# A change to a kernel

A Trainium2 kernel in Tile for eight cores. Each change is traced through the code before it is run; then its result is given, and at the end why.

## The inputs

From the reference program:

~~~python
kernel_name = 'mk_adj_resnorm_d1_adj_1024_4cbaf3'
_drawn_inputs = setup_float32
def setup_float32(seed: int = 0):
    np.random.seed(seed)
    _w = jnp.asarray
    def _rec_inputs():
        import jax
        import jax.numpy as jnp
        _gk = jax.random.key(0)
        x = -0.0002928 + 1 * jax.random.normal(jax.random.fold_in(_gk, 1), (4096, 1024), jnp.float32)
        _w = (1.0 + jnp.arange(4096, dtype=jnp.float32)) ** -0.5
        _w = _w / _w.mean()
        _pij = jnp.clip(0.0078125 * _w[:, None] * _w[None, :], 0.0, 1.0)
        _a = jax.random.uniform(jax.random.fold_in(_gk, 2), (4096, 4096)) < _pij
        _af = _a.astype(jnp.float32)
        adj = _af
        return x, adj
    x, adj = _rec_inputs()
    def _L0_gnn_setup():
        import jax, jax.numpy as jnp
        import numpy as np
        N = 4096
        D_IN = 1024
        H = 16
        DH = D_IN // H
        ALPHA = 0.2
        MASK_VAL = -65500.0
        key = jax.random.key(0)
        ks = jax.random.split(key, 7)
        x = jax.random.normal(ks[0], (N, D_IN), dtype=jnp.float32)
        adj = jax.random.randint(ks[1], (N, N), 0, 2).astype(jnp.float32)
        s = 1.0 / np.sqrt(D_IN)
        W_seq = jax.random.normal(ks[2], (D_IN, D_IN), dtype=jnp.float32) * s
        a1 = jax.random.normal(ks[3], (DH,), dtype=jnp.float32) / np.sqrt(DH)
        a2 = jax.random.normal(ks[4], (DH,), dtype=jnp.float32) / np.sqrt(DH)
        W_out = jax.random.normal(ks[5], (D_IN, D_IN), dtype=jnp.float32) * s
        b_out = jax.random.normal(ks[6], (D_IN,), dtype=jnp.float32) * 0.01
        return {'x': x, 'adj': adj, 'W_seq': W_seq, 'a1': a1, 'a2': a2, 'W_out': W_out, 'b_out': b_out}
    _L0_gnn_all = _L0_gnn_setup()
    _L0_gnn_in = {k: v for k, v in _L0_gnn_all.items() if k in ('W_seq', 'a1', 'a2', 'W_out', 'b_out', )}
    del _L0_gnn_all
    return {
        "x": x,
        "adj": adj,
        "L0_gnn_W_seq": _L0_gnn_in["W_seq"],
        "L0_gnn_a1": _L0_gnn_in["a1"],
        "L0_gnn_a2": _L0_gnn_in["a2"],
        "L0_gnn_W_out": _L0_gnn_in["W_out"],
        "L0_gnn_b_out": _L0_gnn_in["b_out"],
    }
def setup_float32(seed=0):
    import zlib
    import numpy as np
    out = dict(_drawn_inputs(seed))
    spreads = {}
    factors = {'L0_gnn_b_out': 6.155}
    for name, (base, spread) in spreads.items():
        noise = np.random.default_rng([zlib.crc32(name.encode()), seed]).standard_normal(out[name].shape)
        drawn = base * np.exp(spread * noise) if base else spread * noise
        out[name] = jnp.asarray(drawn.astype(out[name].dtype))
    for name, factor in factors.items():
        out[name] = (out[name] * factor).astype(out[name].dtype)
    return out
def setup_inputs():
    return {k: jnp.asarray(v).astype(jnp.bfloat16) for k, v in setup_float32(0).items()}
~~~

## The kernel

This version passes the check below.

~~~python
from contextlib import ExitStack
from concourse import bass, mybir
from concourse import replica_groups as RG
from concourse.libnrt import PhysicalAddress, get_dma_mask_from_physical
from concourse.masks import make_identity
A = mybir.ActivationFunctionType
O = mybir.AluOpType
AX = mybir.AxisListType
BF = mybir.dt.bfloat16
F32 = mybir.dt.float32
P = 128
H = 16
DH = 64
E1 = 65
NG = 4
HG = H // NG
VW = HG * E1
GW = 4 * (VW + HG) + 2 * (VW + HG) + 2
SCORE_LIMIT = 30.0
DEN_LIMIT = 1e-3
def input_shard_spec():
    return {"adj": (("core_a", "core_b", "hbm"), None)}
def kernel(tc, ins, outs):
    nc = tc.nc
    x, adj = ins["x"], ins["adj"]
    wseq, wout = ins["L0_gnn_W_seq"], ins["L0_gnn_W_out"]
    a1, a2, bout = ins["L0_gnn_a1"], ins["L0_gnn_a2"], ins["L0_gnn_b_out"]
    out = outs[0]
    groups = [list(range(8))]
    es = ExitStack()
    with es:
        keep = es.enter_context(tc.sbuf_pool(name="keep", bufs=1))
        ident = keep.tile([P, P], BF, name="ident")
        make_identity(nc, ident[:])
        ones = keep.tile([1, P], BF, name="ones")
        mh = keep.tile([P, 1], F32, name="mh")
        nc.vector.memset(mh[:], -0.5)
        chk = keep.tile([P, 16], F32, name="chk")
        flag = keep.tile([1, 1], mybir.dt.int32, name="flag")
        bo = keep.tile([1, 1024], BF, name="bo")
        R16 = keep.tile([P, 4, H], BF, name="R16")
        sk = keep.tile([P, 4, H, 2], F32, name="sk")
        Bf = keep.tile([P, 4, H], F32, name="Bf")
        Bp = keep.tile([P, 2, H], F32, name="Bp")
        abd = keep.tile([P, 2, 2], BF, name="abd")
        Wa = keep.tile([P, NG, 8, 16], BF, name="Wa")
        hidT = keep.tile([P, 8, 512], BF, name="hidT")
        adjD = keep.tile([P, 4, 5, 512], BF, name="adjD")
        adjX = keep.tile([P, 4, 3, 512], BF, name="adjX")
        An = keep.tile([P, 4, 4, 3, P], BF, name="An")
        Vs = [keep.tile([P, 8, GW], BF, name=f"V{g}") for g in range(NG)]
        Vf = [v[:].rearrange("p r f -> p (r f)") for v in Vs]
        W = Vf[3][:, 0:8192].rearrange("p (g k c) -> p g k c", g=NG, k=8)
        stg = [Vf[3][:, 8192:10752]] + [Vf[2][:, i * 2560:(i + 1) * 2560] for i in range(3)]
        stg = [v.rearrange("p (t j c) -> p t j c", t=4, j=5) for v in stg]
        xs = Vf[2][:, 7680:11776].rearrange("p (t c) -> p t c", t=4)
        rpool = es.enter_context(tc.sbuf_pool(name="rpool", bufs=3))
        body = ExitStack()
        prem = body.enter_context(tc.sbuf_pool(name="prem", bufs=1))
        work = body.enter_context(tc.sbuf_pool(name="work", bufs=4, reuse_waits="tile"))
        xw = body.enter_context(tc.sbuf_pool(name="xw", bufs=6, reuse_waits="tile"))
        small = body.enter_context(tc.sbuf_pool(name="small", bufs=2))
        psA = body.enter_context(tc.psum_pool(name="psA", bufs=2, reuse_waits="tile"))
        psX = body.enter_context(tc.psum_pool(name="psX", bufs=6, reuse_waits="tile"))
        def bank():
            px = psX.tile([P, 512], F32, name="px")
            return px[:]
        def bbank():
            return bank().bitcast(BF).rearrange("p (k c) -> p k c", k=8)
        nc.vector.memset(ones[:], 1.0)
        def vviews(g):
            full = Vs[g][:]
            V = full[:, :, 0:4 * VW].rearrange("p r (t h e) -> p r t h e", t=4, e=E1)
            o = 4 * VW
            C = full[:, :, o:o + 4 * HG].rearrange("p r (t h) -> p r t h", t=4)
            o += 4 * HG
            nC = full[:, :, o:o + 2 * HG].rearrange("p r (t h) -> p r t h", t=2)
            o += 2 * HG
            Vp = full[:, :, o:o + 2 * VW].rearrange("p r (t h e) -> p r t h e", t=2, e=E1)
            return V, C, nC, Vp
        def make_R(h):
            pr = bank()
            for t in range(4):
                nc.tensor.matmul(pr[:, t * P:(t + 1) * P], R16[:, t, h:h + 1].broadcast_to([P, P]), ident[:], start=True, stop=True)
            rb = rpool.tile([P, 512], BF, name="rb")
            nc.scalar.copy(rb[:], pr[:])
            return rb
        with body:
            xT = hidT
            adjDf = adjD[:].rearrange("p q j i -> p (q j i)")
            xsf = Vf[2][:, 7680:11776]
            WT = [v.rearrange("p (c k) -> p c k", c=2) for v in (adjDf[:, 7680:9728], xsf[:, 0:2048], xsf[:, 2048:4096], xsf[:, 0:2048])]
            wv = wseq.rearrange("(k p) c -> p k c", p=P)
            nc.vector.memset(abd[:], 0.0)
            pid = nc.sync.partition_id()
            nc.scalar.dma_start(out=W[:, 0], in_=wv[:, :, 0:256])
            for w, aw in ((0, a1), (1, a2)):
                for hh in range(2):
                    nc.scalar.dma_start(out=abd[hh * DH:(hh + 1) * DH, hh, w:w + 1], in_=aw[:, None])
            for t in range(0, 4, 2):
                nc.sync.dma_start(out=xs[:, t:t + 2, :], in_=x[bass.ds(pid * 512 + t * P, 2 * P), :].rearrange("(t p) c -> p t c", p=P))
            adv = adj.rearrange("(t p) (q c) -> p t q c", p=P, q=4)
            def load_adj(q, after=None):
                st = stg[q]
                for dst, lo, hi in ((An[:, :, q, 0:2, :].rearrange("p t j c -> p t (j c)"), 0, 256),
                                    (st[:, :, 0:2, :].rearrange("p t j c -> p t (j c)"), 256, 512),
                                    (An[:, :, q, 2, :], 512, 640),
                                    (st[:, :, 2:5, :].rearrange("p t j c -> p t (j c)"), 640, 1024)):
                    d = nc.sync.dma_start(out=dst, in_=adv[:, :, q, lo:hi])
                    if after is not None:
                        tc.add_manual_dep(d.ins, after.ins.name, mybir.DependencyInfo(mybir.DependencyClass.Sync, mybir.DependencyReason.DATA), reason="bulk load behind the first exchange")
            for q in range(2):
                load_adj(q)
            nc.sync.dma_start(out=W[:, 1], in_=wv[:, :, 256:512])
            flip = [1]
            def pcopy(dst, src):
                flip[0] ^= 1
                if flip[0]:
                    nc.scalar.copy(dst, src)
                else:
                    nc.vector.tensor_copy(dst, src)
            def W_T(g):
                for c2 in range(2):
                    pt = bbank()
                    for k in range(8):
                        nc.tensor.transpose(pt[:, k, :], W[:, g, k, c2 * P:(c2 + 1) * P], ident[:])
                    pcopy(WT[g][:, c2, :].rearrange("p (k j) -> p k j", k=8), pt)
            def W_a(g):
                psw = bank()[:, 0:64].rearrange("p (k c j) -> p k c j", k=8, c=2)
                for c2 in range(2):
                    for k in range(8):
                        nc.tensor.matmul(psw[:, k, c2, :], WT[g][:, c2, k * P:(k + 1) * P], abd[:].rearrange("p a b -> p (a b)"), start=True, stop=True)
                pw = psw.rearrange("p k c j -> p k (c j)")
                nc.vector.tensor_copy(Wa[:, g, :, 0:8], pw)
                nc.vector.tensor_tensor(Wa[:, g, :, 8:16], pw, Wa[:, g, :, 0:8], op=O.subtract)
            def scores(g):
                pssc = bank()[:, 0:64].rearrange("p (t c) -> p t c", t=4)
                for t in range(4):
                    for k in range(8):
                        nc.tensor.matmul(pssc[:, t], xT[:, k, t * P:(t + 1) * P], Wa[:, g, k, :], start=(k == 0), stop=(k == 7))
                hs = slice(g * HG, (g + 1) * HG)
                lo = small.tile([P, 4, 8], F32, name="lo")
                nc.scalar.copy(lo[:], pssc[:, :, 8:16])
                nc.vector.tensor_tensor(sk[:, :, hs, :].rearrange("p t h w -> p t (h w)"), pssc[:, :, 0:8], lo[:], op=O.add)
                s1v = sk[:, :, hs, 0]
                s2v = sk[:, :, hs, 1]
                mine = prem.tile([P, GW], BF, name=f"mine{g}")
                Vm = mine[:, 0:4 * VW].rearrange("p (t h e) -> p t h e", t=4, e=E1)
                o = 4 * VW
                Cm = mine[:, o:o + 4 * HG].rearrange("p (t h) -> p t h", t=4)
                o += 4 * HG
                nCm = mine[:, o:o + 2 * HG].rearrange("p (t h) -> p t h", t=2)
                o += 2 * HG
                Vp = mine[:, o:o + 2 * VW].rearrange("p (t h e) -> p t h e", t=2, e=E1)
                nc.scalar.activation(Bf[:, :, hs], s2v, A.Exp)
                nc.scalar.activation(Bp[:, :, hs], s2v[:, 0:2], A.Exp, scale=0.2)
                nc.scalar.activation(Cm, s2v, A.Exp, scale=-0.8)
                nc.scalar.copy(Vm[:, :, :, DH], Bf[:, :, hs])
                nc.scalar.copy(Vp[:, :, :, DH], Bp[:, :, hs])
                nc.gpsimd.tensor_scalar(nCm, Cm[:, 0:2, :], -1.0, None, op0=O.mult)
                nc.scalar.activation(R16[:, :, hs], s1v, A.Exp, scale=0.8)
                nc.gpsimd.memset(mine[:, GW - 2:GW], 0.0)
                if g == NG - 1:
                    sq = small.tile([P, 2, 4 * H], F32, name="sq")
                    nc.vector.tensor_tensor(sq[:].rearrange("p w n -> p n w"), sk[:].rearrange("p t h w -> p (t h) w"), sk[:].rearrange("p t h w -> p (t h) w"), op=O.mult)
                    nc.vector.tensor_reduce(out=mine[:, GW - 2:GW - 1], in_=sq[:, 1, :], op=O.max, axis=AX.X)
                    nc.vector.tensor_reduce(out=chk[:, 8:9], in_=sq[:, 0, :], op=O.max, axis=AX.X)
                return mine, Vm, Vp, hs
            W_T(0)
            for t in range(4):
                pt = bbank()
                for k in range(8):
                    nc.tensor.transpose(pt[:, k, :], xs[:, t, k * P:(k + 1) * P], ident[:])
                pcopy(xT[:, :, t * P:(t + 1) * P], pt)
                if t == 2:
                    W_a(0)
            def adjT(q):
                st = stg[q]
                for dst, src, n in ((adjD[:, q, 0:2], st[:, :, 0:2, :], 2), (adjD[:, q, 2:4], st[:, :, 2:4, :], 2),
                                    (adjD[:, q, 4:5], st[:, :, 4:5, :], 1), (adjX[:, q, 0:2], An[:, :, q, 0:2, :], 2),
                                    (adjX[:, q, 2:3], An[:, :, q, 2:3, :], 1)):
                    pt = bbank().rearrange("p (a t) c -> p a t c", a=2)
                    for jj in range(n):
                        for t in range(4):
                            nc.tensor.transpose(pt[:, jj, t, :], src[:, t, jj, :], ident[:])
                    pcopy(dst.rearrange("p a (t i) -> p a t i", t=4), pt[:, 0:n])
            rbs = {}
            last = [None]
            def seqV(g):
                mine, Vm, Vp, hs = scores(g)
                for th in range(2):
                    ps = bank().rearrange("p (t h e) -> p t h e", t=2, e=DH)
                    for t2 in range(2):
                        t = th * 2 + t2
                        for k in range(8):
                            nc.tensor.matmul(
                                ps[:, t2].rearrange("p h e -> p (h e)"), xT[:, k, t * P:(t + 1) * P],
                                W[:, g, k, :], start=(k == 0), stop=(k == 7))
                    tsl = slice(th * 2, th * 2 + 2)
                    last[0] = nc.vector.tensor_tensor(
                        Vm[:, tsl, :, 0:DH], ps, Bf[:, tsl, hs, None].broadcast_to([P, 2, HG, DH]), op=O.mult)
                    if th == 0:
                        nc.vector.tensor_tensor(
                            Vp[:, :, :, 0:DH], ps, Bp[:, :, hs, None].broadcast_to([P, 2, HG, DH]), op=O.mult)
                return mine
            def send(cc, i, g, mine):
                return cc.remote_dma_broadcast_einops(Vs[g][:], mine[:], remote_sem=cc.sems[i], repeat="R p f -> S p R f")
            hids = [None]
            hd = {}
            DJ = ((1, 2, 3), (1, 3, 4), (0, 2, 0), (0, 3, 1), (1, 1, 2))
            XJ = ((0, 0), (0, 1), (1, 0))
            def start_head(h):
                rb = rbs[h] if h in rbs else make_R(h)
                dg = work.tile([P, 4, P], BF, name="dg")
                nc.vector.tensor_tensor(dg[:], rb[:].rearrange("p (t i) -> p t i", t=4), ident[:, None, :].broadcast_to([P, 4, P]), op=O.mult)
                hd[h] = {"rb": rb, "dg": dg, "n": 0, "late": [], "acc": None}
            def stage_a(h, q):
                g, hh = divmod(h, HG)
                V, C, nC, Vp = vviews(g)
                d = hd[h]
                rb, dg = d["rb"], d["dg"]
                xt = []
                for xi, (dr, t) in enumerate(XJ):
                    rm = bank()
                    for ib in range(4):
                        nc.tensor.matmul(rm[:, ib * P:(ib + 1) * P], An[:, ib, q, xi, :], dg[:, ib, :], start=True, stop=True)
                    Tx = xw.tile([P, 512], BF, name="Tx")
                    nc.scalar.activation(Tx[:], rm, A.Relu, bias=nC[:, 2 * q + dr, t, hh:hh + 1])
                    xt.append(Tx)
                T = work.tile([P, 5, 512], BF, name="T")
                for dr, t, s in DJ:
                    nc.vector.tensor_scalar(T[:, s, :], rb[:], C[:, 2 * q + dr, t, hh:hh + 1], None, op0=O.max)
                    if s == 4:
                        nc.gpsimd.tensor_tensor(T[:, 3:5], T[:, 3:5], adjD[:, q, 3:5], op=O.mult)
                nc.vector.tensor_tensor(T[:, 0:3], T[:, 0:3], adjD[:, q, 0:3], op=O.mult)
                d[q] = (xt, T)
            def stage_b(h, q):
                g, hh = divmod(h, HG)
                V, C, nC, Vp = vviews(g)
                d = hd[h]
                xt, T = d.pop(q)
                if d["acc"] is None:
                    d["acc"] = psA.tile([P, 4, E1], F32, name="acc")
                acc = d["acc"]
                def mm(stat, mov):
                    for ib in range(4):
                        n = d["n"]
                        d["n"] += 1
                        nc.tensor.matmul(acc[:, ib, :], stat[:, ib * P:(ib + 1) * P], mov, start=(n == 0), stop=(n == 175))
                for xi, (dr, t) in enumerate(XJ):
                    mm(adjX[:, q, xi, :], Vp[:, 2 * q + dr, t, hh, :])
                for a in d["late"]:
                    mm(*a)
                for xi, (dr, t) in enumerate(XJ):
                    mm(xt[xi][:], V[:, 2 * q + dr, t, hh, :])
                for dr, t, s in DJ[2:]:
                    mm(T[:, s, :], V[:, 2 * q + dr, t, hh, :])
                d["late"] = [(T[:, s, :], V[:, 2 * q + dr, t, hh, :]) for dr, t, s in DJ[0:2]]
                if q == 3 or (h < 2 and q == 1):
                    for a in d["late"]:
                        mm(*a)
                    d["late"] = []
            def finish_head(h):
                acc = hd.pop(h)["acc"]
                rec = work.tile([P, 4], F32, name="rec")
                nc.vector.reciprocal(rec[:], acc[:, :, DH])
                if h == 0:
                    nc.vector.tensor_scalar(chk[:, 9:13], rec[:], SCORE_LIMIT ** 2 * DEN_LIMIT, None, op0=O.mult)
                if h % 2 == 0:
                    hids[0] = work.tile([P, 4, 2, DH], BF, name="hid")
                hid = hids[0]
                for ib in range(4):
                    nc.scalar.activation(hid[:, ib, h % 2, :], acc[:, ib, 0:DH], A.Copy, scale=rec[:, ib:ib + 1])
            def pair_T(h):
                hid = hids[0]
                ph = bbank()
                for ib in range(4):
                    nc.tensor.transpose(ph[:, ib, :], hid[:, ib].rearrange("p a e -> p (a e)"), ident[:])
                nc.scalar.copy(hidT[:, h // 2, :], ph[:, 0:4].rearrange("p t i -> p (t i)"))
            with tc.collective(replica_groups=groups, shared_outs=[Vs[0][:]], sems=1) as cc:
                i0 = send(cc, 0, 0, seqV(0))
                cc.wait_inc(cc.sems[0], i0, acquire=[Vs[0][:]])
            for q in range(2, 4):
                load_adj(q, last[0])
            for g in (2, 3):
                d = nc.sync.dma_start(out=W[:, g], in_=wv[:, :, g * 256:(g + 1) * 256])
                tc.add_manual_dep(d.ins, last[0].ins.name, mybir.DependencyInfo(mybir.DependencyClass.Sync, mybir.DependencyReason.DATA), reason="bulk load behind the first exchange")
            adjT(0)
            rbs[0] = make_R(0)
            W_T(1)
            adjT(1)
            W_a(1)
            m1 = seqV(1)
            with tc.collective(replica_groups=groups, shared_outs=[Vs[1][:]], sems=1) as cc:
                i0 = send(cc, 0, 1, m1)
                cc.wait_inc(cc.sems[0], i0, acquire=[Vs[1][:]])
            wo = Vf[0][:, 0:8192].rearrange("p (k c) -> p k c", k=8)
            xs2 = Vf[0][:, 8192:12288].rearrange("p (t c) -> p t c", t=4)
            def load_tail():
                nc.sync.dma_start(out=bo[:], in_=bout[None, :])
                nc.sync.dma_start(out=wo, in_=wout.rearrange("(k p) c -> p k c", p=P))
                nc.sync.dma_start(out=xs2, in_=x[bass.ds(pid * 512, 512), :].rearrange("(t p) c -> p t c", p=P))
            def raise_flag():
                nc.vector.tensor_copy(chk[:, 0:8], Vs[NG - 1][:, :, GW - 2])
                c1 = small.tile([P, 1], F32, name="c1")
                cb = small.tile([P, 1], BF, name="cb")
                nc.vector.tensor_reduce(out=c1[:], in_=chk[:, 0:13], op=O.max, axis=AX.X)
                nc.vector.tensor_scalar(cb[:], c1[:], 1.0 / SCORE_LIMIT ** 2, 1e4, op0=O.mult, op1=O.min)
                pf = bank()
                nc.tensor.matmul(pf[0:1, 0:P], cb[:], ident[:], start=True, stop=True)
                fm = small.tile([1, 1], F32, name="fm")
                nc.vector.tensor_reduce(out=fm[:], in_=pf[0:1, 0:P], op=O.max, axis=AX.X)
                nc.vector.tensor_scalar(flag[:], fm[:], 1.0, None, op0=O.is_gt)
            def exact_attention():
                S2D = nc.dram_tensor("gat_s2", [H, 4096], F32).ap()
                SQD = nc.dram_tensor("gat_seq", [4096, 1024], BF).ap()
                S2b = Vf[1][:, 0:8192].bitcast(F32)
                arow = Vf[1][:, 8192:12288]
                Wf = Vf[2][:, 0:8192].rearrange("p (k c) -> p k c", k=8)
                uu = Vf[2][:, 0:8192].bitcast(F32)
                Pm = Vf[2][:, 8192:12288]
                madj = Vf[3][:, 0:8192].bitcast(F32)
                PT = Vf[3][:, 8192:12288].rearrange("p (j i) -> p j i", j=32)
                dflat = adjD[:].rearrange("p q j i -> p (q j i)")
                seqh = dflat[:, 0:2048].rearrange("p (j e) -> p j e", j=32)
                hidf = dflat[:, 2048:6144].rearrange("p (t c) -> p t c", t=4)
                xj = dflat[:, 6144:7168]
                xTj = dflat[:, 7168:8192].rearrange("p (k n) -> p k n", k=8)
                sqb = dflat[:, 8192:9216]
                xflat = adjX[:].rearrange("p q j i -> p (q j i)")
                tmp = xflat[:, 0:2048].bitcast(F32)
                av2 = xflat[:, 2048:2048 + DH]
                s2c = xflat[:, 2112:2144].bitcast(F32)
                nc.sync.dma_start(out=Wf, in_=wseq.rearrange("(k p) c -> p k c", p=P))
                nc.sync.dma_start(out=av2, in_=a2[None, :].broadcast_to([P, DH]))
                for jb in range(32):
                    rows = slice(jb * P, (jb + 1) * P)
                    nc.sync.dma_start(out=xj, in_=x[rows, :])
                    pt = bbank()
                    for k in range(8):
                        nc.tensor.transpose(pt[:, k, :], xj[:, k * P:(k + 1) * P], ident[:])
                    nc.vector.tensor_copy(xTj, pt)
                    for c in range(2):
                        cs = slice(c * 512, (c + 1) * 512)
                        ps = bank()
                        for k in range(8):
                            nc.tensor.matmul(ps, xTj[:, k, :], Wf[:, k, cs], start=(k == 0), stop=(k == 7))
                        nc.scalar.copy(sqb[:, cs], ps)
                        nc.vector.tensor_tensor(tmp[:, cs].rearrange("p (h e) -> p h e", e=DH), ps.rearrange("p (h e) -> p h e", e=DH), av2[:, None, :].broadcast_to([P, 8, DH]), op=O.mult)
                        nc.vector.tensor_reduce(out=s2c[:, c * 8:(c + 1) * 8], in_=tmp[:, cs].rearrange("p (h e) -> p h e", e=DH), op=O.add, axis=AX.X)
                    nc.sync.dma_start(out=SQD[rows, :], in_=sqb)
                    with nc.allow_non_contiguous_dma(reason="scores are stored transposed"):
                        nc.sync.dma_start(out=S2D[:, rows].rearrange("h j -> j h"), in_=s2c)
                sqv = SQD.rearrange("(j p) (h e) -> p j h e", p=P, e=DH)
                for ib in range(4):
                    nc.sync.dma_start(out=arow, in_=adj[ib * P:(ib + 1) * P, :])
                    nc.vector.tensor_scalar(madj, arow, -1.0, 65500.0, op0=O.add, op1=O.mult)
                    for h in range(H):
                        nc.sync.dma_start(out=S2b, in_=S2D[h:h + 1, :].broadcast_to([P, 4096]))
                        nc.sync.dma_start(out=seqh, in_=sqv[:, :, h, :])
                        nc.vector.tensor_scalar(uu, S2b, sk[:, ib, h, 0:1], None, op0=O.add)
                        nc.vector.scalar_tensor_tensor(uu, uu, 0.2, uu, op0=O.mult, op1=O.max)
                        nc.vector.tensor_tensor(uu, uu, madj, op=O.add)
                        mx = small.tile([P, 1], F32, name="mx")
                        dn = small.tile([P, 1], F32, name="dn")
                        nc.vector.tensor_reduce(out=mx[:], in_=uu, op=O.max, axis=AX.X)
                        nc.vector.tensor_scalar(mx[:], mx[:], -1.0, None, op0=O.mult)
                        nc.scalar.activation(Pm, uu, A.Exp, bias=mx[:], accum_out=dn[:])
                        nc.vector.reciprocal(dn[:], dn[:])
                        for j8 in range(4):
                            pt = bbank()
                            for j in range(8):
                                nc.tensor.transpose(pt[:, j, :], Pm[:, (j8 * 8 + j) * P:(j8 * 8 + j + 1) * P], ident[:])
                            nc.vector.tensor_copy(PT[:, j8 * 8:(j8 + 1) * 8, :], pt)
                        pa = bank()[:, 0:DH]
                        for j in range(32):
                            nc.tensor.matmul(pa, PT[:, j, :], seqh[:, j, :], start=(j == 0), stop=(j == 31))
                        nc.scalar.activation(hidf[:, ib, h * DH:(h + 1) * DH], pa, A.Copy, scale=dn[:])
                    pt = bbank()
                    for k in range(8):
                        nc.tensor.transpose(pt[:, k, :], hidf[:, ib, k * P:(k + 1) * P], ident[:])
                    nc.vector.tensor_copy(hidT[:, :, ib * P:(ib + 1) * P], pt)
                for po, cs in zip(pos0, CS):
                    nc.tensor.matmul(po, ones[:], bo[:, cs], start=True, stop=False)
                    po_mm(po, 0, cs, range(8))
            steps = [(0, 0), (0, 1), (1, 0), (1, 1), (0, 2), (0, 3), (1, 2), (1, 3)]
            steps += [(h, q) for h in range(2, H) for q in range(4)]
            start_head(0)
            stage_a(0, 0)
            start_head(1)
            ms = {}
            done = []
            for i, (h, q) in enumerate(steps):
                if i + 1 < len(steps):
                    stage_a(*steps[i + 1])
                for hf, at in list(done):
                    if at + 1 == i:
                        finish_head(hf)
                    if at + 3 == i:
                        if hf % 2:
                            pair_T(hf)
                        done.remove((hf, at))
                stage_b(h, q)
                if q == 1 and 0 < h < H - 1:
                    start_head(h + 1)
                if q == 3:
                    done.append((h, i))
                if (h, q) == (4, 1):
                    load_tail()
                if (h, q) == (12, 1):
                    raise_flag()
                if (h, q) == (13, 1):
                    unsafe = nc.values_load(flag[:])
                if i == 1:
                    adjT(2)
                if i == 2:
                    adjT(3)
                if i in (3, 5):
                    g = 2 if i == 3 else 3
                    W_T(g)
                    W_a(g)
                if i in (4, 6):
                    g = 2 if i == 4 else 3
                    ms[g] = seqV(g)
                    if g == 3:
                        with tc.collective(replica_groups=groups, shared_outs=[v[:] for v in Vs[2:4]], sems=2) as cc:
                            i0 = send(cc, 0, 2, ms[2])
                            i1 = send(cc, 1, 3, ms[3])
                            cc.wait_inc(cc.sems[0], i0, acquire=[Vs[2][:]])
                            cc.wait_inc(cc.sems[1], i1, acquire=[Vs[3][:]])
            def po_mm(po, ib, cs, ks):
                for k in ks:
                    nc.tensor.matmul(po, hidT[:, k, ib * P:(ib + 1) * P], wo[:, k, cs], start=False, stop=(k == 7))
            CS = (slice(0, 512), slice(512, 1024))
            pos0 = []
            for cs in CS:
                po = bank()
                nc.tensor.matmul(po, ones[:], bo[:, cs], start=True, stop=False)
                po_mm(po, 0, cs, range(7))
                pos0.append(po)
            acc = hd.pop(H - 1)["acc"]
            rec = work.tile([P, 4], F32, name="rec")
            nc.vector.reciprocal(rec[:], acc[:, :, DH])
            hid = hids[0]
            ph = bbank()
            for ib in range(4):
                hv = hid[:, ib, 1, :]
                if ib % 2:
                    nc.scalar.activation(hv, acc[:, ib, 0:DH], A.Copy, scale=rec[:, ib:ib + 1])
                else:
                    nc.vector.tensor_scalar(hv, acc[:, ib, 0:DH], rec[:, ib:ib + 1], None, op0=O.mult)
            for ib in range(4):
                nc.tensor.transpose(ph[:, ib, :], hid[:, ib].rearrange("p a e -> p (a e)"), ident[:])
                dst = hidT[:, H // 2 - 1, ib * P:(ib + 1) * P]
                if ib % 2:
                    nc.scalar.copy(dst, ph[:, ib, :])
                else:
                    nc.vector.tensor_copy(dst, ph[:, ib, :])
                if ib == 0:
                    for po, cs in zip(pos0, CS):
                        po_mm(po, 0, cs, (7,))
            with tc.If(unsafe, preferred_fallthrough_block=False):
                exact_attention()
            ob = adjX[:].rearrange("p q j i -> p (q j i)")[:, 0:4096].rearrange("p (t c) -> p t c", t=4)
            Gs = [Vf[g][:, 0:8192].rearrange("p (r c) -> p r c", r=8) for g in (1, 2, 3)]
            Gs.append(adjD[:].rearrange("p q j i -> p (q j i)")[:, 0:8192].rearrange("p (r c) -> p r c", r=8))
            z = [Vf[1][:, 8192 + 2048 * i:8192 + 2048 * (i + 1)].bitcast(F32) for i in range(2)]
            u = [Vf[2][:, 8192 + 2048 * i:8192 + 2048 * (i + 1)].bitcast(F32) for i in range(2)]
            ex = [adjX[:].rearrange("p q j i -> p (q j i)")[:, 4096 + 1024 * i:4096 + 1024 * (i + 1)] for i in range(2)]
            ov = out.rearrange("(r t p) c -> p r t c", p=P, t=4)
            cco = body.enter_context(tc.collective(replica_groups=groups, shared_outs=Gs, sems=6))
            for ib in range(4):
                zt = z[ib % 2]
                ut = u[ib % 2]
                et = ex[ib % 2]
                st = small.tile([P, 2, 6], F32, name="st")
                mv_ = small.tile([P, 2], F32, name="mv_")
                rs = small.tile([P, 1], F32, name="rs")
                nm = small.tile([P, 1], F32, name="nm")
                for c in range(2):
                    cs = CS[c]
                    if ib == 0:
                        po = pos0[c]
                    else:
                        po = bank()
                        nc.tensor.matmul(po, ones[:], bo[:, cs], start=True, stop=False)
                        po_mm(po, ib, cs, range(8))
                    nc.scalar.activation(et[:, cs], po, A.Exp)
                    relu_x = nc.vector.scalar_tensor_tensor(ut[:, cs], po, 0.0, xs2[:, ib, cs], op0=O.max, op1=O.add)
                    if ib == 1 and c == 0:
                        tc.add_manual_dep(relu_x.ins, first_done.ins.name, mybir.DependencyInfo(mybir.DependencyClass.NoSync, mybir.DependencyReason.DATA), reason="finish the first block of rows first")
                    nc.vector.scalar_tensor_tensor(zt[:, cs], et[:, cs], 1.0, ut[:, cs], op0=O.min, op1=O.add)
                    nc.vector.bn_stats(out=st[:, c, :], in_=zt[:, cs])
                nc.vector.bn_aggr(out=mv_[:], in_=st[:])
                sd = small.tile([P, 1], F32, name="sd")
                nc.vector.tensor_scalar(sd[:], mv_[:, 1:2], 1e-5, None, op0=O.add)
                nc.gpsimd.tensor_tensor(rs[:], sd[:], mh[:], op=O.pow)
                nc.vector.scalar_tensor_tensor(nm[:], mv_[:, 0:1], -1.0, rs[:], op0=O.mult, op1=O.mult)
                if ib == 0:
                    nc.scalar.activation(ob[:, ib, CS[0]], zt[:, CS[0]], A.Identity, scale=rs[:], bias=nm[:])
                    first_done = nc.vector.tensor_scalar(ob[:, ib, CS[1]], zt[:, CS[1]], rs[:], nm[:], op0=O.mult, op1=O.add)
                else:
                    nc.scalar.activation(ob[:, ib, :], zt[:], A.Identity, scale=rs[:], bias=nm[:])
                pieces = ((2 * ib, CS[0]), (2 * ib + 1, CS[1])) if ib < 2 else ((ib + 2, slice(0, 1024)),)
                for arm in tc.SwitchCoreId([mybir.EngineType.Pool, mybir.EngineType.SP], n=128):
                    rank = arm.logical % 8
                    base = arm.logical - rank
                    tgt = RG.logical_to_physical_core_id(base, arm.node_id_4)
                    pa = PhysicalAddress.from_phys(tgt, node_id=arm.node_id_4)
                    if rank == 0:
                        if ib == 0:
                            cco.wait_entry_barrier(synchronizes=Gs)
                        tot = 0
                        for r in range(1, 8):
                            src = RG.logical_to_physical_core_id(base + r, arm.node_id_4)
                            tot += get_dma_mask_from_physical(src, tgt).bit_count()
                        for si, cs in pieces:
                            cco.wait_inc(cco.sems[si], tot, acquire=[Gs[ib][:, :, cs]])
                        nc.sync.dma_start(out=ov[:, 0, ib, :], in_=ob[:, ib, :])
                        for si, cs in pieces:
                            for r in range(1, 8):
                                nc.sync.dma_start(out=ov[:, r, ib, cs], in_=Gs[ib][:, r, cs])
                    else:
                        mask = get_dma_mask_from_physical(arm.pa.phys, tgt)
                        for si, cs in pieces:
                            cco.remote_dma(Gs[ib][:, rank, cs], ob[:, ib, cs], remote_sem=cco.sems[si], pid=pa.pnc, routing_id=pa.rid, dma_engine_mask=mask)
~~~

## The check

Each version is built for the chip and then run in the instruction-level simulator with its race detector on. The run must end, and the outputs must be finite and agree with the reference within bounds. A version can fail by a data race, a semaphore race, a deadlock, NaN or inf, wrong values, a read of memory that it has not written, or a refusal by the build. The simulator fills memory that was never written with NaN and refuses most reads of bytes that still belong to an earlier tile. Tile gives a tile its slot at its first write; tiles of one tag take their slots in the order in which the code first writes them, while other ready work may be reordered; a deadlock over slots is found when the kernel is built. The race detector takes semaphore waits and drains, with what follows from them, as order. Queue order serves between TensorE's matmuls and transposes, except in the row-tile case below; on another engine it does not order a compute instruction's write after an earlier compute instruction's read, whatever the distance. It also counts as data races, when nothing orders them, two engines on one PSUM bank and 32-partition quadrant, reads included; two matmuls from different row tiles of one tiling mode into one bank and quadrant; and two Pool instructions in which different Q7 cores both read or both write the same 16 partitions, the cores being counted from each operand's start partition. A wait on an engine's compute instruction covers its earlier compute instructions. Most reads of SBUF or PSUM bytes last written under another tensor's name are refused, padding included.

## Change 1, to the kernel above

~~~diff
--- before.py
+++ after.py
@@ -313,7 +313,9 @@
                 nc.vector.tensor_scalar(flag[:], fm[:], 1.0, None, op0=O.is_gt)
             def exact_attention():
                 S2D = nc.dram_tensor("gat_s2", [H, 4096], F32).ap()
+                S1D = nc.dram_tensor("gat_s1", [4, H, P], F32).ap()
                 SQD = nc.dram_tensor("gat_seq", [4096, 1024], BF).ap()
+                HD = nc.dram_tensor("gat_hid", [512, 1024], BF).ap()
                 S2b = Vf[1][:, 0:8192].bitcast(F32)
                 arow = Vf[1][:, 8192:12288]
                 Wf = Vf[2][:, 0:8192].rearrange("p (k c) -> p k c", k=8)
@@ -327,15 +329,21 @@
                 xj = dflat[:, 6144:7168]
                 xTj = dflat[:, 7168:8192].rearrange("p (k n) -> p k n", k=8)
                 sqb = dflat[:, 8192:9216]
+                hh_ = dflat[:, 9216:9216 + DH]
                 xflat = adjX[:].rearrange("p q j i -> p (q j i)")
                 tmp = xflat[:, 0:2048].bitcast(F32)
                 av2 = xflat[:, 2048:2048 + DH]
                 s2c = xflat[:, 2112:2144].bitcast(F32)
+                s1c = xflat[:, 2144:2146].bitcast(F32)
+                mx = xflat[:, 2146:2148].bitcast(F32)
+                dn = xflat[:, 2148:2150].bitcast(F32)
                 nc.sync.dma_start(out=Wf, in_=wseq.rearrange("(k p) c -> p k c", p=P))
                 nc.sync.dma_start(out=av2, in_=a2[None, :].broadcast_to([P, DH]))
-                for jb in range(32):
-                    rows = slice(jb * P, (jb + 1) * P)
-                    nc.sync.dma_start(out=xj, in_=x[rows, :])
+                with nc.allow_non_contiguous_dma(reason="scores are stored transposed"):
+                    for t in range(4):
+                        nc.sync.dma_start(out=S1D[t].rearrange("h p -> p h"), in_=sk[:, t, :, 0])
+                with tc.For_i(0, 32) as jb:
+                    nc.sync.dma_start(out=xj, in_=x[bass.ds(jb * P, P), :])
                     pt = bbank()
                     for k in range(8):
                         nc.tensor.transpose(pt[:, k, :], xj[:, k * P:(k + 1) * P], ident[:])
@@ -348,25 +356,25 @@
                         nc.scalar.copy(sqb[:, cs], ps)
                         nc.vector.tensor_tensor(tmp[:, cs].rearrange("p (h e) -> p h e", e=DH), ps.rearrange("p (h e) -> p h e", e=DH), av2[:, None, :].broadcast_to([P, 8, DH]), op=O.mult)
                         nc.vector.tensor_reduce(out=s2c[:, c * 8:(c + 1) * 8], in_=tmp[:, cs].rearrange("p (h e) -> p h e", e=DH), op=O.add, axis=AX.X)
-                    nc.sync.dma_start(out=SQD[rows, :], in_=sqb)
+                    nc.sync.dma_start(out=SQD[bass.ds(jb * P, P), :], in_=sqb)
                     with nc.allow_non_contiguous_dma(reason="scores are stored transposed"):
-                        nc.sync.dma_start(out=S2D[:, rows].rearrange("h j -> j h"), in_=s2c)
+                        nc.sync.dma_start(out=S2D[:, bass.ds(jb * P, P)].rearrange("h j -> j h"), in_=s2c)
                 sqv = SQD.rearrange("(j p) (h e) -> p j h e", p=P, e=DH)
-                for ib in range(4):
-                    nc.sync.dma_start(out=arow, in_=adj[ib * P:(ib + 1) * P, :])
+                with tc.For_i(0, 4) as ib:
+                    nc.sync.dma_start(out=arow, in_=adj[bass.ds(ib * P, P), :])
                     nc.vector.tensor_scalar(madj, arow, -1.0, 65500.0, op0=O.add, op1=O.mult)
-                    for h in range(H):
-                        nc.sync.dma_start(out=S2b, in_=S2D[h:h + 1, :].broadcast_to([P, 4096]))
-                        nc.sync.dma_start(out=seqh, in_=sqv[:, :, h, :])
-                        nc.vector.tensor_scalar(uu, S2b, sk[:, ib, h, 0:1], None, op0=O.add)
+                    with tc.For_i(0, H) as h:
+                        nc.sync.dma_start(out=S2b, in_=S2D[bass.ds(h, 1), :].broadcast_to([P, 4096]))
+                        nc.sync.dma_start(out=seqh, in_=sqv[:, :, bass.ds(h, 1), :].rearrange("p j o e -> p (j o) e"))
+                        with nc.allow_non_contiguous_dma(reason="one score a partition"):
+                            nc.sync.dma_start(out=s1c, in_=S1D[bass.ds(ib, 1), bass.ds(h, 1), :].rearrange("a b p -> p (a b)"))
+                        nc.vector.tensor_scalar(uu, S2b, s1c, None, op0=O.add)
                         nc.vector.scalar_tensor_tensor(uu, uu, 0.2, uu, op0=O.mult, op1=O.max)
                         nc.vector.tensor_tensor(uu, uu, madj, op=O.add)
-                        mx = small.tile([P, 1], F32, name="mx")
-                        dn = small.tile([P, 1], F32, name="dn")
-                        nc.vector.tensor_reduce(out=mx[:], in_=uu, op=O.max, axis=AX.X)
-                        nc.vector.tensor_scalar(mx[:], mx[:], -1.0, None, op0=O.mult)
-                        nc.scalar.activation(Pm, uu, A.Exp, bias=mx[:], accum_out=dn[:])
-                        nc.vector.reciprocal(dn[:], dn[:])
+                        nc.vector.tensor_reduce(out=mx, in_=uu, op=O.max, axis=AX.X)
+                        nc.vector.tensor_scalar(mx, mx, -1.0, None, op0=O.mult)
+                        nc.scalar.activation(Pm, uu, A.Exp, bias=mx, accum_out=dn)
+                        nc.vector.reciprocal(dn, dn)
                         for j8 in range(4):
                             pt = bbank()
                             for j in range(8):
@@ -375,7 +383,10 @@
                         pa = bank()[:, 0:DH]
                         for j in range(32):
                             nc.tensor.matmul(pa, PT[:, j, :], seqh[:, j, :], start=(j == 0), stop=(j == 31))
-                        nc.scalar.activation(hidf[:, ib, h * DH:(h + 1) * DH], pa, A.Copy, scale=dn[:])
+                        nc.scalar.activation(hh_, pa, A.Copy, scale=dn)
+                        nc.sync.dma_start(out=HD[bass.ds(ib * P, P), bass.ds(h * DH, DH)], in_=hh_)
+                nc.sync.dma_start(out=hidf, in_=HD.rearrange("(t p) c -> p t c", p=P))
+                for ib in range(4):
                     pt = bbank()
                     for k in range(8):
                         nc.tensor.transpose(pt[:, k, :], hidf[:, ib, k * P:(k + 1) * P], ident[:])
~~~

### Trace

1. The diff, hunk by hunk.
 - Hunk 1 adds the DRAM tensors `S1D` [4, 16, 128] F32 and `HD` [512, 1024] BF.
 - Hunk 2 adds `hh_` at `dflat` 9216:9280. It adds `s1c`, `mx` and `dn` at `xflat` 2144:2150, four DMAs from `sk` to `S1D`, and a runtime loop `tc.For_i(0, 32) as jb` with an `x[bass.ds(jb * P, P), :]` load.
 - Hunk 3 makes the stores to `SQD` and `S2D` dynamic and turns the `ib` and `h` loops into nested `For_i`. Indexing of `S2D`, `sqv`, `S1D` and `adj` becomes dynamic, the per-partition scalar is now `s1c`, and the `small` tags `mx` and `dn` go.
 - Hunk 4 writes the head result to `hh_` and then `HD`, loads `hidf` from `HD`, and runs a static `ib` loop for the transposes.

2. Where does this code run? All of it is inside `with tc.If(unsafe, preferred_fallthrough_block=False)`. `unsafe` comes from `flag`, which is 1 when `fm` exceeds 1.0. `fm` is the largest of the squared scores and `rec*900*1e-3`, over 900. A score is x·W·a with W scaled by 1/32 and a by 1/8, so its spread is near 1. Even a value of 6 gives 36/900 = 0.04. For the denominator, the last rows have w near 0.5 and the mean row sum is about 0.0078·0.5·4096 = 16 neighbours, so `rec` stays far below the 1000 that would trip. Expected `flag` is 0 and the body is skipped. The build must still accept the body, and the skipped path must stay consistent.

3. Are the new views in range and aligned? `adjD` has 4·5·512 = 10240 elements per partition, so 9216:9280 fits. `sqb` ends at 9216, so there is no overlap. `adjX` has 6144. `s2c` takes 2112:2144, `s1c` 2144:2146, `mx` 2146:2148 and `dn` 2148:2150. Byte starts are 4288, 4292 and 4296, each a multiple of 4, and each bitcast to F32 gives [P, 1]. `av2` occupies 2048:2112. All are disjoint.

4. Operand legality.
 - `tensor_scalar(uu, S2b, s1c, ...)` takes an F32 [P, 1] scalar in SBUF starting at partition 0, as `S2b` does.
 - `activation(Pm, uu, A.Exp, bias=mx, accum_out=dn)` has the shapes and dtypes the old tiles had.
 - `activation(hh_, pa, A.Copy, scale=dn)` reads PSUM and writes bf16 to SBUF, [128, 64] on both sides.
 - No Pool instruction touches PSUM.

5. DMA shapes.
 - `S1D[t]` is [16, 128] and becomes [128, 16], while `sk[:, t, :, 0]` is [128, 16] with step 2. Both are F32, so there is no cast on the SP queue. There are 2048 single-element runs over 16 engines, far below the 65,535 per engine that the Trainium skill's DMA page gives as the limit. The four sit under `allow_non_contiguous_dma`.
 - `S1D[bass.ds(ib, 1), bass.ds(h, 1), :]` is [1, 1, 128] and becomes [128, 1], equal to `s1c`. First trip offset 0, last (3, 15) offset 3·2048 + 15·128 = 8064, ending at 8192 = 4·16·128.
 - `sqv[:, :, bass.ds(h, 1), :]` is [128, 32, 1, 64], and merging `(j o)` gives [128, 32, 64], equal to `seqh`. The merge involves a count of 1, so no address is ambiguous. Whether the builder's rearrange accepts unequal strides on unit dims is not printed.
 - `HD[bass.ds(ib * P, P), bass.ds(h * DH, DH)]` is [128, 64]. Last trip rows 384:512 and columns 960:1024 are inside [512, 1024].
 - `HD.rearrange("(t p) c -> p t c", p=P)` is [128, 4, 1024], equal to `hidf`.

6. Loop bounds. `jb` = 0 loads rows 0:128, `jb` = 16 rows 2048:2176 and `jb` = 31 rows 3968:4096 of `x`, and the stores to `SQD` and `S2D` use the same ranges. `ib` = 0 to 3 covers 512 rows of the sharded `adj`. No SBUF operand has a dynamic offset. Two that would have needed one, `sk[:, ib, h, 0:1]` and `hidf[:, ib, ...]`, now go through DRAM. Is there a Python use of a runtime `ib` left? The final `for ib in range(4)` rebinds it to an int before `hidf[:, ib, k * P:...]` and `hidT[:, :, ib * P:...]`.

7. PSUM slots inside runtime loops. `psX` has 6 slots, and `pos0` holds two across the `If`. The `jb` body uses `pt` and two `ps`. The `h` body uses four `pt` and one `pa`, five in turn over four remaining slots, each released after its copy. The last reader of `pt` is the copy to `PT`, which waits on nothing later in the same body, so no cycle forms. With `psA` the total is 8 banks, unchanged.

8. Loop-carried hazards. `S2b`, `uu`, `seqh`, `PT`, `hh_` and `s1c` are rewritten each trip. The back edge of a default `For_i` drains and runs an all-engine barrier with semaphore reset, so a trip's readers end before the next trip's writers. The read of `S1D` after its write, and of `HD` after the loop, crosses DRAM. Such edges depend on tracking of the named DRAM tensors. The exit of a loop is a barrier as well, and neither access happens with `flag` at 0.

9. Does the skipped path disturb semaphores? Resets inside the loops happen only in the taken arm, and Tile generates every wait and reset of both arms. An `If` schedules its contents as a discrete unit. The collectives before it close with their `wait_inc`, and `cco` opens after it, so no hand-held collective semaphore is live in a loop. The exact join code is not printed.

10. Removed tiles. `small` loses the tags `mx` and `dn`, so SBUF use does not grow. No later line names either outside `exact_attention`. `pos0`, `CS` and `po_mm` are all defined before the call, and both `po` groups restart with `start=True` in that arm. `ob` and `ex` overwrite `xflat` after the `If`, ordered through tile tracking of `adjX`. In the skipped arm `hidT`, `pos0` and the vector work are as before.

11. Weighing. No printed line yields a race, a wrong index, an illegal operand or an uninitialised read on the path that runs. The riskiest new item is the pair of runtime-indexed DMAs with unit-dim merges inside `For_i` nested in `tc.If`. `"a b p -> p (a b)"` yields exactly [128, 1] and closes on shape, which leaves only builder acceptance open. The forecast is that this version passes. A build refusal is the next most likely outcome.

Verdict before the run: it passes the check (chance of passing: 80 in 100).

### Result

The version deadlocked.

~~~text
concourse.bass_interp.DeadlockException: Deadlock detected!
Tile px_6004 (needed by I-5968, BassTileLoopBlock from kernel.py::363) is waiting for a slot of tag 'px' (without tag= or offset=, a tile's tag is its name) of pool 'psX' (bufs=6); only 2 of that tag's slots are held (by px_5877, px_5886), but this control-flow block can't start until as many are free as its body uses.
If the tiles on a line above must be live at the same time, raise bufs= for their tag or give some of them another tag.
Core 0, ins I-6079, InstDMACopy from kernel.py::388 deadlocked waiting for instruction I-6078, InstDMACopy from kernel.py::387 to complete in instruction I-6079
Core 0, ins I-6081, InstMatmult from kernel.py::392 deadlocked waiting for instruction I-6079, InstDMACopy from kernel.py::388 to complete in instruction I-6081
Core 0, ins I-6081, InstMatmult from kernel.py::392 deadlocked waiting for instruction I-6045, InstMatmult from kernel.py::385 to start in instruction I-6081
Core 0, ins I-6082, InstMatmult from kernel.py::392 deadlocked waiting for instruction I-6079, InstDMACopy from kernel.py::388 to complete in instruction I-6082
Core 0, ins I-6082, InstMatmult from kernel.py::392 deadlocked waiting for instruction I-6081, InstMatmult from kernel.py::392 to start in instruction I-6082
Core 0, ins I-6082, InstMatmult from kernel.py::392 deadlocked waiting for instruction I-6045, InstMatmult from kernel.py::385 to start in instruction I-6082
Core 0, ins I-6083, InstMatmult from kernel.py::392 deadlocked waiting for instruction I-6081, InstMatmult from kernel.py::392 to start in instruction I-6083
Core 0, ins I-6083, InstMatmult from kernel.py::392 deadlocked waiting for instruction I-6045, InstMatmult from /opt
~~~

## Trying a fix

The message names tile `px_6004`, tag `px`, as needed by loop block I-5968 from line 363. Counting from the diff's header, 363 is `with tc.For_i(0, 4) as ib:`, which encloses the `h` loop. The two held slots, `px_5877` and `px_5886`, are `pos0`, live across the `If`. Four of six are free. The inner body names four `pt` in the `j8` loop and one `pa`: five. Step 7 let them turn over four slots, but this block must find five free before it starts. The change to `For_i` set this off; the `jb` body uses three and fits. Lines 387 to 392 only wait behind the block; the message's last line is cut. A repair can bring the body to four or fewer. `pos0` is needed by the skipped arm and all eight banks are taken, so one `pt` shared by the four `j8` passes is the place.

~~~diff
--- before.py
+++ after.py
@@ -376,6 +376,6 @@
                         nc.scalar.activation(Pm, uu, A.Exp, bias=mx, accum_out=dn)
                         nc.vector.reciprocal(dn, dn)
+                        pt = bbank()
                         for j8 in range(4):
-                            pt = bbank()
                             for j in range(8):
                                 nc.tensor.transpose(pt[:, j, :], Pm[:, (j8 * 8 + j) * P:(j8 * 8 + j + 1) * P], ident[:])
~~~

The nested body now names two `px` tiles, `pt` and `pa`, against four free slots, so the block at line 363 can start. Each later set of transposes rewrites `pt` after the copy to `PT`, an order that Tile tracks on one tile. No PSUM or SBUF is added. The remaining risk is a fault hidden behind this one, in lowering the nested loops or in the join after the `If`; it weighs less than the cured count. Chance of passing: 80 in 100.

The patched version passed the check.

The run confirms that a body with two `px` tiles fits beside `pos0`; the patched version was not run on a chip. One sentence before the run needs correcting: line 387, the store to `HD`, is inside the block, as is the matmul of line 385; it is lines 388 and 392 that wait behind it. The patch cures the fault for the check and keeps the runtime loops. It gives up an overlap: each `j8` pass's transposes wait for the previous copy to `PT`. Two `pt` tiles used in turn would also fit the count. With `flag` expected at 0, the pass proves little about the values of the taken arm.

## Why change 1 failed

The rule that decides is that a runtime loop's block, where its body uses at most `bufs` tiles of a tag and none that already holds a slot, needs the slots for its whole body free before it starts, nested loops included. It comes from the message, "can't start until as many are free as its body uses"; no line of the kernel prints it. Before the change the loops were Python `range` loops, so each tile took its slot separately and an earlier one could be released in between.

On a chip. The build stops while the instructions are being ordered, so no program exists and nothing reaches a chip.

The trace in hindsight. Step 7 went wrong. It had the exact numbers, "five in turn over four remaining slots, each released after its copy", and then closed the question with "no cycle forms". It assumed without checking that tiles rotate inside a runtime loop as they do in unrolled Python code. It tested whether a reader of `pt` waits on something later in the body, not how slots are granted to a block.

The printed code gave both sides of the sum, but not the rule for granting them. Step 9's remark that an `If` schedules its contents as a discrete unit does not supply it. Step 7 should have left the question open and named it as the main risk.

Step 11 then named the runtime-indexed DMAs as the riskiest new item. The patched version keeps them and the build accepts them. The arithmetic of steps 3, 5 and 6 recounts correctly.

To carry over. When a Python `range` loop becomes `tc.For_i`, count every tile of each tag that its body uses, nested loops included, and, where the count is at most `bufs`, compare it with `bufs` minus the tiles live across the loop that the body does not use. Here four free slots did not serve five tiles used in turn, so release within the body did not lower the number needed at the start.
